# Moving the per-pixel inverse-root chain ahead of the score reductions on the Vector engine, with the GpSimd step held until it ends

A Trainium2 kernel in raw Bass, reviewed for correctness before it was run.

## The reference

~~~python
import numpy as np
import jax
import jax.numpy as jnp
def _softmax(x, axis=-1):
    return jax.nn.softmax(x, axis=axis)
def _gelu(x):
    return jax.nn.gelu(x, approximate=True)
def _silu(x):
    return jax.nn.silu(x)
def _sigmoid(x):
    return jax.nn.sigmoid(x)
def _layernorm(x, axis=-1, eps=1e-5):
    m = jnp.mean(x, axis=axis, keepdims=True)
    v = jnp.var(x, axis=axis, keepdims=True)
    return (x - m) / jnp.sqrt(v + eps)
def _scatter_add(tgt, idx, src, axis=0):
    return tgt.at[idx].add(src)
def _segment_sum(src, seg, n):
    return jax.ops.segment_sum(src, seg, n)
kernel_name = 'mk_metaformer_d2_conv_nchw96_b774d8'
def setup_inputs(seed: int = 0):
    np.random.seed(seed)
    _w = jnp.asarray
    def _rec_inputs():
        import jax
        import jax.numpy as jnp
        _gk = jax.random.key(seed)
        x = -0.0003483 + 1 * jax.random.normal(jax.random.fold_in(_gk, 1), (16, 96, 96, 96), jnp.float32)
        return x
    x = _rec_inputs()
    def _L0_conv_setup():
        import jax, jax.numpy as jnp
        import numpy as np
        K = 3
        def _unfold(x, k):
            n, c, H, W = x.shape
            Lh, Lw = (H // k, W // k)
            p = x.reshape(n, c, Lh, k, Lw, k)
            p = p.transpose(0, 2, 4, 1, 3, 5)
            return p.reshape(n, Lh * Lw, c, k, k)
        def _fold(p, n, Lh, Lw, ch, k):
            p = p.reshape(n, Lh, Lw, ch, k, k)
            p = p.transpose(0, 3, 1, 4, 2, 5)
            return p.reshape(n, ch, Lh * k, Lw * k)
        def _forward(x, w_mask, w_i1, b_i1, w_i2, b_i2, w_l1, b_l1, w_l2, b_l2, w_conv):
            n, c, H, W = x.shape
            k = K
            Lh, Lw = (H // k, W // k)
            L = Lh * Lw
            NL = n * L
            patches = _unfold(x, k).reshape(NL, c, k, k)
            x_norm = jnp.sqrt((patches ** 2).sum(axis=1))
            w_norm = jnp.sqrt((w_mask ** 2).sum(axis=1))
            y = jnp.einsum('ncij,vc->nvij', patches, w_mask)
            y = y / (x_norm[:, None] * w_norm[None, :, None, None])
            flat = y.reshape(NL, -1)
            idx = jnp.argmax(flat, axis=1)
            max_sim = jnp.take_along_axis(flat, idx[:, None], axis=1)
            max_ch = idx // (k * k)
            max_col = idx % (k * k)
            sim_map_max = jnp.take_along_axis(y, jnp.broadcast_to(max_ch[:, None, None, None], (NL, 1, k, k)), axis=1).reshape(NL, k * k)
            x_flat = patches.reshape(NL, c, k * k)
            max_act = jnp.take_along_axis(x_flat, jnp.broadcast_to(max_col[:, None, None], (NL, c, 1)), axis=2)[:, :, 0]
            vc_vec = w_mask[max_ch]
            integrate = max_act * max_sim + vc_vec * (1.0 - max_sim)
            inp = jnp.concatenate([integrate, sim_map_max], axis=1)
            h = jax.nn.leaky_relu(inp @ w_i1.T + b_i1, 0.2)
            vcs = jnp.tanh(h @ w_i2.T + b_i2)
            h1 = jax.nn.relu(vcs @ w_l1.T + b_l1)
            h2 = h1 @ w_l2.T + b_l2
            h2 = h2.reshape(NL, c // k, k, k)
            out_p = jnp.einsum('ncij,oc->noij', h2, w_conv)
            return _fold(out_p, n, Lh, Lw, c, k)
        key = jax.random.key(seed)
        ks = jax.random.split(key, 12)
        n, ch, res, k, vc = (16, 96, 96, 3, 512)
        c_in = ch // k
        l1_out = c_in * k * k
        s = 0.05
        return {'x': jax.random.normal(ks[0], (n, ch, res, res), jnp.float32), 'w_mask': jax.random.normal(ks[1], (vc, ch), jnp.float32) * s, 'w_i1': jax.random.normal(ks[2], (ch * 3, ch + k * k), jnp.float32) * s, 'b_i1': jnp.zeros((ch * 3,), jnp.float32), 'w_i2': jax.random.normal(ks[3], (ch, ch * 3), jnp.float32) * s, 'b_i2': jnp.zeros((ch,), jnp.float32), 'w_l1': jax.random.normal(ks[4], (l1_out // 2, ch), jnp.float32) * s, 'b_l1': jnp.zeros((l1_out // 2,), jnp.float32), 'w_l2': jax.random.normal(ks[5], (l1_out, l1_out // 2), jnp.float32) * s, 'b_l2': jnp.zeros((l1_out,), jnp.float32), 'w_conv': jax.random.normal(ks[6], (ch, c_in), jnp.float32) * s}
    _L0_conv_all = _L0_conv_setup()
    _L0_conv_in = {k: v for k, v in _L0_conv_all.items() if k in ('w_mask', 'w_i1', 'b_i1', 'w_i2', 'b_i2', 'w_l1', 'b_l1', 'w_l2', 'b_l2', 'w_conv', )}
    del _L0_conv_all
    def _L0_ffn_setup():
        import jax, jax.numpy as jnp
        import numpy as np
        def _float_quantize(x, exp_bits, man_bits):
            bias = 2 ** (exp_bits - 1) - 1
            _, e = jnp.frexp(x)
            e = e - 1
            e = jnp.maximum(e, 1 - bias)
            scale = jnp.exp2((e - man_bits).astype(x.dtype))
            q = jnp.round(x / scale) * scale
            max_val = jnp.asarray((2.0 - 2.0 ** (-man_bits)) * 2.0 ** bias, x.dtype)
            q = jnp.where(jnp.abs(q) > max_val, jnp.sign(q) * jnp.inf, q)
            return jnp.where(x == 0, jnp.zeros_like(x), q)
        EXP_MUL, MAN_MUL = (5, 2)
        EXP_ACC, MAN_ACC = (5, 10)
        q_mul = lambda x: _float_quantize(x, EXP_MUL, MAN_MUL)
        q_acc = lambda x: _float_quantize(x, EXP_ACC, MAN_ACC)
        def _qlinear(x, W, b):
            y = q_acc(jnp.einsum('bsk,nk->bsn', q_mul(x), q_mul(W)))
            return q_acc(y + q_mul(b))
        key = jax.random.key(seed)
        ks = jax.random.split(key, 5)
        n_embd, hidden = (96, 4 * 96)
        B, S = (16, 4096)
        s_in = 1.0 / np.sqrt(n_embd)
        s_h = 1.0 / np.sqrt(hidden)
        return {'x': jax.random.normal(ks[0], (B, S, n_embd), jnp.float32), 'W1': jax.random.normal(ks[1], (hidden, n_embd), jnp.float32) * s_in, 'b1': jax.random.normal(ks[2], (hidden,), jnp.float32) * s_in, 'W2': jax.random.normal(ks[3], (n_embd, hidden), jnp.float32) * s_h, 'b2': jax.random.normal(ks[4], (n_embd,), jnp.float32) * s_h}
    _L0_ffn_all = _L0_ffn_setup()
    _L0_ffn_in = {k: v for k, v in _L0_ffn_all.items() if k in ('W1', 'b1', 'W2', 'b2', )}
    del _L0_ffn_all
    def _L1_conv_setup():
        import jax, jax.numpy as jnp
        import numpy as np
        K_CONST = 2.0
        KERNEL = 5
        ALPHA = 0.0001
        BETA = 0.75
        key = jax.random.key(seed)
        x = jax.random.normal(key, (16, 96, 224, 224), dtype=jnp.float32)
        return {'x': x}
    _L1_conv_all = _L1_conv_setup()
    _L1_conv_in = {k: v for k, v in _L1_conv_all.items() if k in ()}
    del _L1_conv_all
    def _L1_ffn_setup():
        import jax, jax.numpy as jnp
        import numpy as np
        def _float_quantize(x, exp_bits, man_bits):
            bias = 2 ** (exp_bits - 1) - 1
            _, e = jnp.frexp(x)
            e = e - 1
            e = jnp.maximum(e, 1 - bias)
            scale = jnp.exp2((e - man_bits).astype(x.dtype))
            q = jnp.round(x / scale) * scale
            max_val = jnp.asarray((2.0 - 2.0 ** (-man_bits)) * 2.0 ** bias, x.dtype)
            q = jnp.where(jnp.abs(q) > max_val, jnp.sign(q) * jnp.inf, q)
            return jnp.where(x == 0, jnp.zeros_like(x), q)
        EXP_MUL, MAN_MUL = (5, 2)
        EXP_ACC, MAN_ACC = (5, 10)
        q_mul = lambda x: _float_quantize(x, EXP_MUL, MAN_MUL)
        q_acc = lambda x: _float_quantize(x, EXP_ACC, MAN_ACC)
        def _qlinear(x, W, b):
            y = q_acc(jnp.einsum('bsk,nk->bsn', q_mul(x), q_mul(W)))
            return q_acc(y + q_mul(b))
        key = jax.random.key(seed)
        ks = jax.random.split(key, 5)
        n_embd, hidden = (96, 4 * 96)
        B, S = (16, 4096)
        s_in = 1.0 / np.sqrt(n_embd)
        s_h = 1.0 / np.sqrt(hidden)
        return {'x': jax.random.normal(ks[0], (B, S, n_embd), jnp.float32), 'W1': jax.random.normal(ks[1], (hidden, n_embd), jnp.float32) * s_in, 'b1': jax.random.normal(ks[2], (hidden,), jnp.float32) * s_in, 'W2': jax.random.normal(ks[3], (n_embd, hidden), jnp.float32) * s_h, 'b2': jax.random.normal(ks[4], (n_embd,), jnp.float32) * s_h}
    _L1_ffn_all = _L1_ffn_setup()
    _L1_ffn_in = {k: v for k, v in _L1_ffn_all.items() if k in ('W1', 'b1', 'W2', 'b2', )}
    del _L1_ffn_all
    return {
        "x": x,
        "L0_conv_w_mask": _L0_conv_in["w_mask"],
        "L0_conv_w_i1": _L0_conv_in["w_i1"],
        "L0_conv_b_i1": _L0_conv_in["b_i1"],
        "L0_conv_w_i2": _L0_conv_in["w_i2"],
        "L0_conv_b_i2": _L0_conv_in["b_i2"],
        "L0_conv_w_l1": _L0_conv_in["w_l1"],
        "L0_conv_b_l1": _L0_conv_in["b_l1"],
        "L0_conv_w_l2": _L0_conv_in["w_l2"],
        "L0_conv_b_l2": _L0_conv_in["b_l2"],
        "L0_conv_w_conv": _L0_conv_in["w_conv"],
        "L0_ffn_W1": _L0_ffn_in["W1"],
        "L0_ffn_b1": _L0_ffn_in["b1"],
        "L0_ffn_W2": _L0_ffn_in["W2"],
        "L0_ffn_b2": _L0_ffn_in["b2"],
        "L1_ffn_W1": _L1_ffn_in["W1"],
        "L1_ffn_b1": _L1_ffn_in["b1"],
        "L1_ffn_W2": _L1_ffn_in["W2"],
        "L1_ffn_b2": _L1_ffn_in["b2"],
    }
def reference(x, L0_conv_w_mask, L0_conv_w_i1, L0_conv_b_i1, L0_conv_w_i2, L0_conv_b_i2, L0_conv_w_l1, L0_conv_b_l1, L0_conv_w_l2, L0_conv_b_l2, L0_conv_w_conv, L0_ffn_W1, L0_ffn_b1, L0_ffn_W2, L0_ffn_b2, L1_ffn_W1, L1_ffn_b1, L1_ffn_W2, L1_ffn_b2):
    import jax
    import jax.numpy as jnp
    def _L0_conv_ref(x, w_mask, w_i1, b_i1, w_i2, b_i2, w_l1, b_l1, w_l2, b_l2, w_conv):
        import jax, jax.numpy as jnp
        import numpy as np
        K = 3
        def _unfold(x, k):
            n, c, H, W = x.shape
            Lh, Lw = (H // k, W // k)
            p = x.reshape(n, c, Lh, k, Lw, k)
            p = p.transpose(0, 2, 4, 1, 3, 5)
            return p.reshape(n, Lh * Lw, c, k, k)
        def _fold(p, n, Lh, Lw, ch, k):
            p = p.reshape(n, Lh, Lw, ch, k, k)
            p = p.transpose(0, 3, 1, 4, 2, 5)
            return p.reshape(n, ch, Lh * k, Lw * k)
        def _forward(x, w_mask, w_i1, b_i1, w_i2, b_i2, w_l1, b_l1, w_l2, b_l2, w_conv):
            n, c, H, W = x.shape
            k = K
            Lh, Lw = (H // k, W // k)
            L = Lh * Lw
            NL = n * L
            patches = _unfold(x, k).reshape(NL, c, k, k)
            x_norm = jnp.sqrt((patches ** 2).sum(axis=1))
            w_norm = jnp.sqrt((w_mask ** 2).sum(axis=1))
            y = jnp.einsum('ncij,vc->nvij', patches, w_mask)
            y = y / (x_norm[:, None] * w_norm[None, :, None, None])
            flat = y.reshape(NL, -1)
            idx = jnp.argmax(flat, axis=1)
            max_sim = jnp.take_along_axis(flat, idx[:, None], axis=1)
            max_ch = idx // (k * k)
            max_col = idx % (k * k)
            sim_map_max = jnp.take_along_axis(y, jnp.broadcast_to(max_ch[:, None, None, None], (NL, 1, k, k)), axis=1).reshape(NL, k * k)
            x_flat = patches.reshape(NL, c, k * k)
            max_act = jnp.take_along_axis(x_flat, jnp.broadcast_to(max_col[:, None, None], (NL, c, 1)), axis=2)[:, :, 0]
            vc_vec = w_mask[max_ch]
            integrate = max_act * max_sim + vc_vec * (1.0 - max_sim)
            inp = jnp.concatenate([integrate, sim_map_max], axis=1)
            h = jax.nn.leaky_relu(inp @ w_i1.T + b_i1, 0.2)
            vcs = jnp.tanh(h @ w_i2.T + b_i2)
            h1 = jax.nn.relu(vcs @ w_l1.T + b_l1)
            h2 = h1 @ w_l2.T + b_l2
            h2 = h2.reshape(NL, c // k, k, k)
            out_p = jnp.einsum('ncij,oc->noij', h2, w_conv)
            return _fold(out_p, n, Lh, Lw, c, k)
        return _forward(x, w_mask, w_i1, b_i1, w_i2, b_i2, w_l1, b_l1, w_l2, b_l2, w_conv)
    def _L0_ffn_ref(x, W1, b1, W2, b2):
        import jax, jax.numpy as jnp
        import numpy as np
        def _float_quantize(x, exp_bits, man_bits):
            bias = 2 ** (exp_bits - 1) - 1
            _, e = jnp.frexp(x)
            e = e - 1
            e = jnp.maximum(e, 1 - bias)
            scale = jnp.exp2((e - man_bits).astype(x.dtype))
            q = jnp.round(x / scale) * scale
            max_val = jnp.asarray((2.0 - 2.0 ** (-man_bits)) * 2.0 ** bias, x.dtype)
            q = jnp.where(jnp.abs(q) > max_val, jnp.sign(q) * jnp.inf, q)
            return jnp.where(x == 0, jnp.zeros_like(x), q)
        EXP_MUL, MAN_MUL = (5, 2)
        EXP_ACC, MAN_ACC = (5, 10)
        q_mul = lambda x: _float_quantize(x, EXP_MUL, MAN_MUL)
        q_acc = lambda x: _float_quantize(x, EXP_ACC, MAN_ACC)
        def _qlinear(x, W, b):
            y = q_acc(jnp.einsum('bsk,nk->bsn', q_mul(x), q_mul(W)))
            return q_acc(y + q_mul(b))
        h = jax.nn.relu(_qlinear(x, W1, b1))
        y = _qlinear(h, W2, b2)
        return y
    def _L1_conv_ref(x):
        import jax, jax.numpy as jnp
        import numpy as np
        K_CONST = 2.0
        KERNEL = 5
        ALPHA = 0.0001
        BETA = 0.75
        s = jnp.sum(x * x, axis=1, keepdims=True)
        w = jnp.ones((1, 1, KERNEL, KERNEL), dtype=x.dtype)
        y = jax.lax.conv_general_dilated(s, w, window_strides=(1, 1), padding='SAME', dimension_numbers=('NCHW', 'OIHW', 'NCHW'))
        return x / (K_CONST + ALPHA * y) ** BETA
    def _L1_ffn_ref(x, W1, b1, W2, b2):
        import jax, jax.numpy as jnp
        import numpy as np
        def _float_quantize(x, exp_bits, man_bits):
            bias = 2 ** (exp_bits - 1) - 1
            _, e = jnp.frexp(x)
            e = e - 1
            e = jnp.maximum(e, 1 - bias)
            scale = jnp.exp2((e - man_bits).astype(x.dtype))
            q = jnp.round(x / scale) * scale
            max_val = jnp.asarray((2.0 - 2.0 ** (-man_bits)) * 2.0 ** bias, x.dtype)
            q = jnp.where(jnp.abs(q) > max_val, jnp.sign(q) * jnp.inf, q)
            return jnp.where(x == 0, jnp.zeros_like(x), q)
        EXP_MUL, MAN_MUL = (5, 2)
        EXP_ACC, MAN_ACC = (5, 10)
        q_mul = lambda x: _float_quantize(x, EXP_MUL, MAN_MUL)
        q_acc = lambda x: _float_quantize(x, EXP_ACC, MAN_ACC)
        def _qlinear(x, W, b):
            y = q_acc(jnp.einsum('bsk,nk->bsn', q_mul(x), q_mul(W)))
            return q_acc(y + q_mul(b))
        h = jax.nn.relu(_qlinear(x, W1, b1))
        y = _qlinear(h, W2, b2)
        return y
    def _gn(v, G=32, eps=1e-5):
        B_, C_, H_, W_ = v.shape
        g = v.reshape(B_, G, C_ // G, H_, W_)
        m = jnp.mean(g, axis=(2, 3, 4), keepdims=True)
        s = jnp.var(g, axis=(2, 3, 4), keepdims=True)
        return ((g - m) / jnp.sqrt(s + eps)).reshape(v.shape)
    def _ln_c(v, eps=1e-6):
        m = jnp.mean(v, axis=1, keepdims=True)
        s = jnp.var(v, axis=1, keepdims=True)
        return (v - m) / jnp.sqrt(s + eps)
    def _ln_t(v, eps=1e-5):
        m = jnp.mean(v, axis=-1, keepdims=True)
        s = jnp.var(v, axis=-1, keepdims=True)
        return (v - m) / jnp.sqrt(s + eps)
    def _to_tokens(v):
        B_, C_, H_, W_ = v.shape
        return v.reshape(B_, C_, H_ * W_).transpose(0, 2, 1)
    def _from_tokens(t, like):
        B_, C_, H_, W_ = like.shape
        return t.transpose(0, 2, 1).reshape(B_, C_, H_, W_)
    x = x + _L0_conv_ref(_ln_c(x), L0_conv_w_mask, L0_conv_w_i1, L0_conv_b_i1, L0_conv_w_i2, L0_conv_b_i2, L0_conv_w_l1, L0_conv_b_l1, L0_conv_w_l2, L0_conv_b_l2, L0_conv_w_conv)
    t = _to_tokens(x)
    t = t + _L0_ffn_ref(_ln_t(t), L0_ffn_W1, L0_ffn_b1, L0_ffn_W2, L0_ffn_b2)
    x = _from_tokens(t, x)
    x = x + _L1_conv_ref(_ln_c(x))
    t = _to_tokens(x)
    t = t + _L1_ffn_ref(_ln_t(t), L1_ffn_W1, L1_ffn_b1, L1_ffn_W2, L1_ffn_b2)
    x = _from_tokens(t, x)
    return x
_drawn_inputs = setup_inputs
def setup_inputs(seed=0):
    import zlib
    import numpy as np
    out = dict(_drawn_inputs(seed))
    spreads = {'L0_conv_b_i1': (0.0, 0.1),
     'L0_conv_b_i2': (0.0, 0.1),
     'L0_conv_b_l1': (0.0, 0.1),
     'L0_conv_b_l2': (0.0, 0.1)}
    factors = {}
    for name, (base, spread) in spreads.items():
        noise = np.random.default_rng([zlib.crc32(name.encode()), seed]).standard_normal(out[name].shape)
        drawn = base * np.exp(spread * noise) if base else spread * noise
        out[name] = jnp.asarray(drawn.astype(out[name].dtype))
    for name, factor in factors.items():
        out[name] = (out[name] * factor).astype(out[name].dtype)
    return out
~~~

## The kernel before

This version passed the check below.

Parts that the change does not touch are left out, as marked.

~~~python
from contextlib import ExitStack
import numpy as np
import concourse.bass as bass
from concourse import mybir
from concourse.alu_op_type import AluOpType as ALU
F32, BF16, F16 = mybir.dt.float32, mybir.dt.bfloat16, mybir.dt.float16
F8, U16, U32 = mybir.dt.float8e5, mybir.dt.uint16, mybir.dt.uint32
ACT = mybir.ActivationFunctionType
AX = mybir.AxisListType
P = 128
K = 3
J = K * K
PC = 32
PR = P // PC
SLOTS = 8
C = 96
V = 512
HID = 384
HC = HID // P
D1 = C + J
M1 = 3
LH = 72
G = 3
GW = J // G * P
XA = 5
YA = 5
UNITS = G + HC * G + 2
TO_E5M2 = float(2 ** 31)
SHIFTS = [(dv, dh) for dv in (0, -1, 1) for dh in (0, -1, 1)]
CROSS = [(dv, dh) for dv in (-1, 1) for dh in (0, -1, 1)]
WINDOW_PARTS = len(SHIFTS) + len(CROSS)
WIN_TURN = 4
PARTS = dict(fs=4, f1=3, f2=2, f3=1, back=0, tail=-1, root2=-2, columns=-10, pre=-11, rear=-12, rtail=-13)
RING = 16
XT = 4
ROOT_SEED = float(0x5F3759DF)
LRN_POLY = np.polynomial.Chebyshev.interpolate(
    lambda w: (2.0 + w) ** -0.75, 6, domain=[0, 25e-4 * C]).convert(kind=np.polynomial.Polynomial).coef
def score_bank(j):
    return (j if j < WIN_TURN else j + 1) % 2
class Chain:
    def __init__(self, eng, sem, per):
# ... lines 43 to 45 left out
    def add(self, *made):
# ... lines 47 to 49 left out
        assert self.per is None or self.done <= self.per
    def wait(self):
        if not isinstance(self.base, int) or self.base + self.done > 0:
            self.eng.wait_ge(self.sem, self.base + self.done)
    def link(self, *made):
        self.add(*made)
        self.wait()
def wait_past(eng, sem, value):
    if not isinstance(value, int) or value > 0:
# ... lines 59 to 63 left out
def build(nc, x_tok, x_chan, wm_in, wi1_in, wi2_in, wl1_in, wl2_in, wconv_in, bmlp_in, ffn_in, shift_in,
          ident_in, iota_in, row_in, table, out):
    NT = x_tok.shape[0]
    NI = NT // SLOTS
    ctx = ExitStack()
    with ctx:
        def sb(name, shape, dt=F32):
            return ctx.enter_context(nc.sbuf_tensor(name, shape, dt))
        def sem(name):
            return ctx.enter_context(nc.semaphore(name))
# ... lines 74 to 121 left out
        junk = sb("junk", [P, 2, J])
        wmean = [sb(f"wmean_{i}", [P, 1]) for i in range(2)]
        wrstd = [sb(f"wrstd_{i}", [P, 1]) for i in range(2)]
        win = [sb(f"win_{i}", [P, C]) for i in range(2)]
        winT = sb("winT", [P, P])
        vtop = sb("vtop", [P, 8])
# ... lines 128 to 131 left out
        dots = sb("dots", [P, J])
        mix = sb("mix", [P, 3])
        wnorm = sb("wnorm", [P, C])
        inp = sb("inp", [P, D1])
        inpT = sb("inpT", [D1, P])
# ... lines 137 to 165 left out
        banks = ctx.enter_context(nc.psum_tensor("banks", [P, 8, 512], F32))
# ... lines 167 to 176 left out
        score_ready, score_taken = sem("score_ready"), sem("score_taken")
        stats_ready, args_ready, root_ready = sem("stats_ready"), sem("args_ready"), sem("root_ready")
        mom_chain, root_chain = sem("moments_pool_chain"), sem("root_vector_chain")
        pick_ready = sem("pick_ready")
# ... lines 181 to 201 left out
        class Step:
            def __init__(self, n, slot, like=None):
# ... lines 204 to 213 left out
                self.stats = k + 4 if any(0 <= known + PARTS[x] < NT for x in ("fs", "f3", "tail")) else None
                self.moments = k + 3 if any(0 <= known + PARTS[x] < NT for x in ("f1", "back", "root2")) else None
                self.windows = n - 1 if known % SLOTS == 1 and self.root2 is not None else None
                self.lrn = n - 1 if known % SLOTS == 2 and 0 <= known - 1 + PARTS["root2"] < NT else None
# ... lines 218 to 277 left out
        def _(pe):
# ... lines 279 to 317 left out
            def score(f1, f2, p, j0, j1):
                if j0 == 0:
                    pe.wait_ge(xc_loaded[p], landed(f1, p))
                for j in range(j0, j1):
                    pe.wait_ge(score_taken, f1 * J + j + (2 if j == WIN_TURN else 1))
                    if j == WIN_TURN + 1 and f2 is not None:
                        pe.wait_ge(vidx_ready, f2 + 1)
                    last = pe.matmul(ps_score[score_bank(j)], xc[p][:, j, :], wcT[:, :], start=True, stop=True)
                    last.then_inc(score_ready, 1)
            def win_turn(f2, p):
                pe.wait_ge(win_loaded, (f2 + 1) * 16)
                wait_past(pe, winT_ready, f2)
                pe.transpose(ps_a[0:C, 0:P], win[p][:, :], ident[:, :]).then_inc(win_turned, 1)
            def win_scores(f1, f2):
                pe.wait_ge(winT_ready, f2 + 1)
                pe.wait_ge(score_taken, NT * J + 2 if f1 is None else f1 * J + WIN_TURN + 1)
                pe.matmul(ps_score[0], winT[:, :], wcT[:, :], start=True, stop=True).then_inc(win_scored, 1)
            def mlp_turn(f3):
# ... lines 336 to 381 left out
            def body(k):
                def scores(j0, j1):
                    if k.f1 is not None:
                        score(k.f1, k.f2, k.q, j0, j1)
                def hidden_units(ffn, tile, first, units):
                    if tile is not None:
                        fill(ffn, tile, G + first, units)
                scores(0, 2)
                if k.tail is not None:
                    fill(ffn0, k.tail, G + HC * G, 2)
# ... lines 392 to 400 left out
                if k.f2 is not None:
                    win_turn(k.f2, k.q)
                scores(2, 3)
                hidden_units(ffn1, k.rear, 0, 2)
                scores(3, WIN_TURN)
                if k.f3 is not None:
                    if k.f2 is not None:
# ... lines 408 to 414 left out
                hidden_units(ffn1, k.rear, 4, 2)
                scores(WIN_TURN, 5)
                hidden_units(ffn1, k.rear, 6, 3)
                if k.f3 is not None:
                    conv(k.f3)
                scores(5, 6)
                scores(6, 7)
                if k.back is not None:
                    fill(ffn0, k.back, 0, G)
                hidden_units(ffn0, k.back, 0, 2)
                scores(7, 8)
                hidden_units(ffn0, k.back, 2, 2)
                window_sums(k, 0, 5)
                scores(8, J)
                hidden_units(ffn0, k.back, 4, 2)
                window_sums(k, 5, 10)
# ... lines 431 to 436 left out
        def _(act):
# ... lines 438 to 491 left out
            def body(k):
# ... lines 493 to 530 left out
                if k.back is not None:
                    act.wait_ge(root_ready, k.moments + 1)
                    act.wait_ge(x1_ready, k.back + 1)
                    norm(ffn0, x1[k.p], roots[k.p][:, 0, :], nb1)
# ... lines 535 to 546 left out
        def _(dve):
# ... lines 548 to 564 left out
            dve.wait_ge(w_loaded, 16 * 15)
            w.link(nc.vector.tensor_copy(ident_b[:, :], ident[:, :]),
                   nc.vector.tensor_copy(w1q8[:], w1raw[:], saturate=False), nc.vector.tensor_copy(w2q8[:], w2raw[:], saturate=False),
                   nc.vector.tensor_copy(b1q8[:], b1raw[:], saturate=False), nc.vector.tensor_copy(b2q8[:], b2raw[:], saturate=False),
                   nc.vector.tensor_tensor(wsq[:], wm[:], wm[:], ALU.mult))
            w.link(nc.vector.tensor_copy(w1q[0:C], w1q8[:]), nc.vector.tensor_copy(w2q[:], w2q8[:]),
                   nc.vector.tensor_copy(b1q[:], b1q8[:]), nc.vector.tensor_copy(b2q[:], b2q8[:]),
                   nc.vector.tensor_copy(wtab[:, :, 0:C], wm[:]),
                   nc.vector.tensor_reduce(wsum[:, 0, :], wsq[:], AX.X, ALU.add))
            nc.vector.memset(junk[:], 0.0).then_inc(consts, 1)
            dve.wait_ge(w_root_ready, 1)
            w.link(nc.vector.tensor_tensor(wsum[:, 2, :], wsum[:, 1, :], wsum[:, 1, :], ALU.mult))
            w.link(nc.vector.tensor_tensor(wsum[:, 2, :], wsum[:, 2, :], wsum[:, 0, :], ALU.mult))
            w.link(nc.vector.tensor_scalar(wsum[:, 2, :], wsum[:, 2, :], -0.5, 1.5, ALU.mult, ALU.add))
            w.link(nc.vector.tensor_tensor(wsum[:, 1, :], wsum[:, 1, :], wsum[:, 2, :], ALU.mult))
            for q in range(V // P):
                last = nc.vector.tensor_scalar(wsq[:, q, :], wm[:, q, :], wsum[:, 1, q:q + 1], None, ALU.mult)
            w.link(last)
            w.link(nc.vector.tensor_reduce(wsum[:, 2, :], wsq[:], AX.X, ALU.add))
            w.link(nc.vector.tensor_scalar(wsum[:, 3, :], wsum[:, 2, :], -1.0 / C, None, ALU.mult))
            for q in range(V // P):
                last = nc.vector.tensor_scalar(wtab[:, q, C:2 * C], wsq[:, q, :], wsum[:, 3, q:q + 1], None, ALU.add)
# ... lines 587 to 590 left out
            def inverse_root(chain, x, y, t, xh):
# ... lines 592 to 595 left out
                for _ in range(3):
                    chain.wait()
                    chain.add(nc.vector.tensor_tensor(t, y, y, ALU.mult))
                    yield
                    chain.wait()
                    chain.add(nc.vector.tensor_tensor(t, t, xh, ALU.mult))
                    yield
                    chain.wait()
                    chain.add(nc.vector.scalar_tensor_tensor(out=y, in0=t, scalar=1.5, in1=y, op0=ALU.add,
                                                             op1=ALU.mult))
                    yield
            def pixel_roots(k):
                dve.wait_ge(args_ready, k.moments + 1)
                if k.back is not None:
                    wait_past(dve, ffn0.x8_ready, k.back)
                rc.begin(k.moments)
                flat = lambda b: b[:, :, :].rearrange("p a j -> p (a j)")
                y = flat(roots[k.p])
                yield from inverse_root(rc, flat(args), y, rtmp[:, 0, :], rtmp[:, 1, :])
                rc.wait()
                nc.vector.scalar_tensor_tensor(out=nb1[:, :], in0=mom[k.p][:, 0, :], scalar=-1.0,
                                               in1=roots[k.p][:, 0, :], op0=ALU.mult,
                                               op1=ALU.mult).then_inc(root_ready, 1)
                yield
            def group_stats(which, src, between):
                hold(dve, passed["vector"])
                for j in range(J):
                    last = nc.vector.bn_stats(st3[:, which, j, :], src[:, j, :])
                    run(between, 1)
                return last
            def score_max(f1, p, j0, j1):
                for j in range(j0, j1):
                    dve.wait_ge(score_ready, f1 * J + j + 1)
                    nc.vector.tensor_reduce(mx[p][:, j:j + 1], ps_score[score_bank(j)], AX.X,
                                            ALU.max).then_inc(score_taken, 1)
            f1c = Chain(dve, f1_chain, 5)
            def select(f1, p):
                dve.wait_ge(score_taken, (f1 + 1) * J + 2)
                dve.wait_ge(root_ready, f1 + 1)
                f1c.begin(f1)
                f1c.add(nc.vector.tensor_tensor(sim[p][:, :], mx[p][:, :], roots[p][:, 3, :], ALU.mult))
                yield
                f1c.wait()
                hold(dve, passed["vector"])
                f1c.add(nc.vector.max(top[p][:, :], sim[p][:, :]))
                yield
                f1c.wait()
                hold(dve, passed["vector"])
                f1c.add(nc.vector.max_index(jidx[:, :], top[p][:, :], sim[p][:, :]))
                yield
                f1c.wait()
                wait_past(dve, win_loaded, f1 * 16)
                hold(dve, passed["vector"])
                nc.vector.tensor_tensor(xrow[:, :], jidx[:, 0:1], row_base[:, f1:f1 + 1] if isinstance(f1, int) else
                                        row_base[:, bass.ds(f1, 1)], ALU.add).then_inc(xrow_ready, 1)
                f1c.add(nc.vector.tensor_copy(jf[:, :], jidx[:, 0:1]))
                yield
                f1c.wait()
                f1c.add(nc.vector.tensor_scalar(pick[p][:, :], iota[:, :], jf[:, 0:1], None, ALU.is_equal))
                yield
                f1c.wait()
                nc.vector.scalar_tensor_tensor(out=junk[:, 0, :], in0=pick[p][:, :], scalar=1.0, in1=mom[p][:, 1, :],
                                               op0=ALU.mult, op1=ALU.mult, accum_out=wmean[p][:, 0:1])
                nc.vector.scalar_tensor_tensor(out=junk[:, 1, :], in0=pick[p][:, :], scalar=1.0, in1=roots[p][:, 1, :],
                                               op0=ALU.mult, op1=ALU.mult,
                                               accum_out=wrstd[p][:, 0:1]).then_inc(pick_ready, 1)
                yield
            f2c, f3c = Chain(dve, f2_chain, 1), Chain(dve, f3_chain, 4)
            def win_vector(f2, between):
                dve.wait_ge(win_scored, f2 + 1)
                hold(dve, passed["vector"])
                f2c.begin(f2)
                f2c.add(nc.vector.max(vtop[:, :], ps_score[0]))
                next(between, None)
                f2c.wait()
                hold(dve, passed["vector"])
                nc.vector.max_index(vidx[:, :], vtop[:, :], ps_score[0]).then_inc(vidx_ready, 1)
                next(between, None)
            def mlp_input(f3, q):
                top_q = top[q][:, 0:1]
                dve.wait_ge(prod_dot_ready, f3 + 1)
                dve.wait_ge(pick_ready, f3 + 1)
                dve.wait_ge(win_loaded, (f3 + 1) * 16)
                f3c.begin(f3)
                f3c.link(nc.vector.tensor_reduce(dots[:, :], half_dot[:, :, :], AX.X, ALU.add),
                         nc.vector.tensor_scalar(mix[:, 0:1], wrstd[q][:, 0:1], top_q, None, ALU.mult),
                         nc.vector.tensor_scalar(mix[:, 1:2], top_q, -1.0, 1.0, ALU.mult, ALU.add))
                nc.vector.tensor_tensor(inp[:, C:D1], dots[:, :], roots[q][:, 3, :], ALU.mult)
                f3c.link(nc.vector.tensor_scalar(wnorm[:, :], win[q][:, :], wmean[q][:, 0:1], mix[:, 0:1],
                                                 ALU.subtract, ALU.mult))
                nc.vector.scalar_tensor_tensor(out=inp[:, 0:C], in0=wrow[:, 0:C], scalar=mix[:, 1:2],
                                               in1=wnorm[:, :], op0=ALU.mult, op1=ALU.add).then_inc(inp_ready, 1)
            def leaky(f2):
                dve.wait_ge(z1_ready, f2 + 1)
                nc.vector.scalar_tensor_tensor(out=h[:].rearrange("c m p -> c (m p)"), in0=z1[:, :], scalar=0.2,
                                               in1=z1[:, :], op0=ALU.mult, op1=ALU.max).then_inc(h_ready, 1)
            def residual1(f2, q):
                dve.wait_ge(conv_made, f2 + 1)
                wait_past(dve, x2_ready, f2 - 1)
                x_in = at(xt, f2 & XT - 1)
                for bank, j0, j1 in ((ps_a, 0, YA), (ps_b, YA, J)):
                    last = nc.vector.tensor_tensor(x1[q][:, j0:j1, :].rearrange("p j c -> p (j c)"),
                                                   x_in[:, j0:j1, :].rearrange("p j c -> p (j c)"),
                                                   bank[:, 0:(j1 - j0) * C], ALU.add)
                last.then_inc(x1_ready, 1)
            def hidden(ffn, tile, between):
                def relu(c):
                    dve.wait_ge(ffn.taken, tile * UNITS + 2 + G + (c + 1) * G)
                    nc.vector.tensor_scalar(ffn.hid[:, c, :], ffn.hid[:, c, :], b1q[:, ffn.layer, c:c + 1], 0.0,
                                            ALU.add, ALU.max).then_inc(ffn.rounded, 1)
                def round_up(c):
                    dve.wait_ge(ffn.rounded, tile * HC + c + 1)
                    bits = ffn.hid[:, c, :].bitcast(U16)
                    nc.vector.tensor_scalar(bits, bits, TO_E5M2, TO_E5M2, ALU.add,
                                            ALU.subtract).then_inc(ffn.hid_ready, 1)
                relu(0)
                run(between, 1)
                for c in range(1, HC):
                    relu(c)
                    run(between, 1)
                    round_up(c - 1)
                    run(between, 1)
                round_up(HC - 1)
            def lrn_columns(n, pre):
                flat = lambda b: b[:, :, :].rearrange("p s j -> p (s j)")
                alpha, beta, rstd, bias = (flat(b) for b in cols_i)
                w, t, rg, arg, xh = (lbuf[:, i, :] for i in range(5))
                dve.wait_ge(box_made, n + 1)
                if pre is not None:
                    wait_past(dve, cols_ready, pre + 1)
                lc.begin(n)
                nc.vector.tensor_scalar(w, ps_b[:, 0:SLOTS * J], 1e-4, None,
                                        ALU.mult).then_inc(box_ready, 1)
                yield
                dve.wait_ge(box_ready, n + 1)
                lc.add(nc.vector.tensor_scalar(t, w, float(LRN_POLY[-1]), None, ALU.mult))
                yield
                for c in LRN_POLY[-2:0:-1]:
                    lc.wait()
                    lc.add(nc.vector.scalar_tensor_tensor(out=t, in0=t, scalar=float(c), in1=w, op0=ALU.add,
                                                          op1=ALU.mult))
                    yield
                lc.wait()
                lc.add(nc.vector.scalar_tensor_tensor(out=rg, in0=t, scalar=float(LRN_POLY[0]), in1=flat(rstd_i),
                                                      op0=ALU.add, op1=ALU.mult))
                yield
                lc.wait()
                lc.add(nc.vector.tensor_scalar(alpha, rg, 1.0, None, ALU.add),
                       nc.vector.scalar_tensor_tensor(out=beta, in0=flat(mean_i), scalar=-1.0, in1=rg,
                                                      op0=ALU.mult, op1=ALU.mult))
                yield
                lc.wait()
                lc.add(nc.vector.tensor_tensor(t, alpha, alpha, ALU.mult))
                yield
                lc.wait()
                lc.add(nc.vector.tensor_tensor(arg, t, flat(var_i), ALU.mult))
                yield
                lc.wait()
                lc.add(nc.vector.tensor_scalar(arg, arg, 1e-5, None, ALU.add))
                yield
                lc.wait()
                yield from inverse_root(lc, arg, rstd, t, xh)
                lc.wait()
                assert lc.done == lc.per
                nc.vector.scalar_tensor_tensor(out=bias, in0=flat(mean_i), scalar=-1.0, in1=rstd, op0=ALU.mult,
                                               op1=ALU.mult).then_inc(lrn_ready, 1)
                yield
            def run(between, count=None):
                while count != 0 and next(between, "end") != "end":
                    count = None if count is None else count - 1
            def body(k):
                between = pixel_roots(k) if k.moments is not None else iter(())
                def scores(j0, j1, links=0):
                    for j in range(j0, j1):
                        if k.f1 is not None:
                            score_max(k.f1, k.p, j, j + 1)
                        run(between, links)
                factors = lrn_columns(k.lrn, k.pre) if k.lrn is not None else iter(())
                run(factors, 1)
                if k.f3 is not None:
                    mlp_input(k.f3, k.p)
                scores(0, 1, 2)
                scores(1, 2, 2)
                if k.f3 is not None:
                    leaky(k.f3)
                scores(2, WIN_TURN, 1)
                if k.fs is not None:
                    dve.wait_ge(xt_loaded[k.p], landed(k.fs, k.p))
                    last = group_stats(1, at(xt, k.fs & XT - 1), between)
                if k.f2 is not None:
                    win_vector(k.f2, between)
                run(between)
                between = factors
                scores(WIN_TURN, 5, 2)
                if k.tail is not None:
                    dve.wait_ge(x2_ready, k.tail + 1)
                    last = group_stats(2, at(x2, k.tail & RING - 1), between)
                if k.rear is not None:
                    hidden(ffn1, k.rear, between)
                scores(5, 7, 1)
                if k.f3 is not None:
                    residual1(k.f3, k.q)
                scores(7, 8)
                if k.f3 is not None:
                    dve.wait_ge(x1_ready, k.f3 + 1)
                    last = group_stats(0, x1[k.q], between)
                run(between)
                if k.stats is not None:
                    last.then_inc(stats_ready, 1)
                scores(8, J)
                between = select(k.f1, k.p) if k.f1 is not None else iter(())
                if k.back is not None:
                    hidden(ffn0, k.back, between)
                run(between)
            steps(dve, body)
        @block.gpsimd
        def _(pool):
            tt = nc.gpsimd.tensor_tensor
            for stored in x4_stored:
                nc.gpsimd.sem_inc(stored, 16)
            pool.wait_ge(consts, 1)
            tt(wsum[:, 1, :], wsum[:, 0, :], pow_half[:, 0:V // P], ALU.pow).then_inc(w_root_ready, 1)
            MOMENTS = 9
            mc = Chain(pool, mom_chain, MOMENTS)
            def moments(tile, p):
                pool.wait_ge(stats_ready, tile + 1)
                wait_past(pool, root_ready, tile)
                mc.begin(tile)
                of = lambda i: st3[:, :, :, i]
                t = [mtmp[:, i, :, :] for i in range(3)]
                mc.link(tt(t[0], of(1), of(4), ALU.subtract), tt(t[1], of(1), of(4), ALU.add),
                        tt(t[2], of(2), of(5), ALU.add))
                mc.link(tt(t[0], t[0], t[0], ALU.mult), tt(mom[p][:, :, :], t[1], half[:, :, :], ALU.mult))
                mc.link(tt(t[0], t[0], c24[:, :, :], ALU.mult))
                mc.link(tt(ss3[:, :, :], t[0], t[2], ALU.add))
                mc.link(tt(var3[:, :, :], ss3[:, :, :], inv_c[:, :, :], ALU.mult))
                hold(pool, passed["pool"])
                mc.add(nc.gpsimd.tensor_copy(args[:, 3, :], ss3[:, 1, :]))
                tt(args[:, 0:3, :], var3[:, :, :], eps[:, :, :], ALU.add).then_inc(args_ready, 1)
            def gather_pixel(f1, p):
                pool.wait_ge(xrow_ready, f1 + 1)
                wait_past(pool, inp_ready, f1 - 1)
                hold(pool, passed["pool"])
                nc.gpsimd.indirect_dma_start(
                    out=win[p][:, :], out_offset=None, in_=x_tok.rearrange("t p j c -> (t p j) c"),
                    in_offset=bass.IndirectOffsetOnAxis(ap=xrow[:, 0:1], axis=0)).then_inc(win_loaded, 16)
            def gather(f2):
                pool.wait_ge(vidx_ready, f2 + 1)
                wait_past(pool, inp_ready, f2)
                hold(pool, passed["pool"])
                nc.gpsimd.indirect_dma_start(
                    out=wrow[:, :], out_offset=None, in_=table[:, :],
                    in_offset=bass.IndirectOffsetOnAxis(ap=vidx[:, 0:1], axis=0)).then_inc(wrow_loaded, 16)
            def dot_product(f2):
                pool.wait_ge(wrow_loaded, (f2 + 1) * 16)
                hold(pool, passed["pool"])
                unit = wrow[:, C:2 * C].rearrange("p (o c) -> p o c", o=1).broadcast_to([P, J, C])
                tt(prod_dot[:, :, :], at(xt, f2 & XT - 1), unit, ALU.mult).then_inc(dot_chain, 1)
                pool.wait_ge(dot_chain, f2 + 1)
                tt(half_dot[:, :, :], prod_dot[:, :, 0:C // 2], prod_dot[:, :, C // 2:C],
                   ALU.add).then_inc(prod_dot_ready, 1)
            def ffn_output(ffn, tile, x, dst, ready):
                pool.wait_ge(ffn.taken, (tile + 1) * UNITS + 2)
                wait_past(pool, ready, tile)
                b2 = b2q[:, ffn.layer, :].rearrange("p (o c) -> p o c", o=1).broadcast_to([P, J, C])
                tt(ffn.f[:, :, :], ffn.y[:, :, :], b2, ALU.add).then_inc(ffn.f_ready, 1)
                pool.wait_ge(ffn.f_ready, tile + 2)
                hold(pool, passed["pool"])
                tt(dst, x, ffn.f[:, :, :], ALU.add).then_inc(ready, 1)
            def tile_columns(k):
                pool.wait_ge(lrn_ready, k.columns_image + 1)
                wait_past(pool, ffn1.x8_ready, k.columns - 1)
                hold(pool, passed["pool"])
                for i in range(4):
                    last = nc.gpsimd.tensor_copy(cols[k.p][:, i, :], at(cols_i[i], k.columns & SLOTS - 1))
                last.then_inc(cols_ready, 1)
            def lrn_rest(k):
                pool.wait_ge(cols_ready, k.pre + 1)
                wait_past(pool, x4_ready, k.pre - XT + 1)
                hold(pool, passed["pool"])
                n = J - XA
                alpha, beta = (cols[k.q][:, i, XA:J].rearrange("p (j o) -> p j o", o=1).broadcast_to([P, n, C])
                               for i in range(2))
                x3_rest = x3[:, k.pre3, XA:J, :]
                tt(x3_rest, at(x2, k.pre & RING - 1)[:, XA:J, :], alpha, ALU.mult).then_inc(x3_chain, 1)
                pool.wait_ge(x3_chain, k.pre + 1)
                tt(x3_rest, x3_rest, beta, ALU.add).then_inc(x3_rest_ready, 1)
            r2c = Chain(pool, root2_chain, 2)
            def keep_root2(k):
                pool.wait_ge(root_ready, k.moments + 1)
                wait_past(pool, lrn_ready, k.root2_image)
                hold(pool, passed["pool"])
                r2c.begin(k.root2)
                slot = k.root2 & SLOTS - 1
                r = roots[k.p][:, 2, :]
                r2c.add(tt(r2[:, :], r, r, ALU.mult))
                nc.gpsimd.tensor_copy(at(mean_i, slot), mom[k.p][:, 2, :])
                nc.gpsimd.tensor_copy(at(var_i, slot), var3[:, 2, :])
                nc.gpsimd.tensor_copy(at(rstd_i, slot), r)
                r2c.wait()
                hold(pool, passed["pool"])
                r2c.link(tt(at(sq_i, slot), ss3[:, 2, :], r2[:, :], ALU.mult))
            lp = Chain(pool, lrn_pool, 11)
            def window_parts(n):
                lp.begin(n)
                s = sq_i[:, :, :].rearrange("p s j -> p (s j)")
                hold(pool, passed["pool"])
                s3 = s.rearrange("p (m j) -> p m j", j=K)
                own, left, right = (row[:, i, :].rearrange("p (m j) -> p m j", j=K) for i in range(3))
                col = lambda a, j: a[:, :, j:j + 1]
                lp.link(tt(col(right, 2), col(s3, 0), col(s3, 1), ALU.add),
                        tt(col(left, 0), col(s3, 1), col(s3, 2), ALU.add),
                        nc.gpsimd.tensor_copy(col(left, 1), col(s3, 2)),
                        nc.gpsimd.tensor_copy(col(right, 1), col(s3, 0)))
                lp.link(*[tt(col(own, j), col(right, 2), col(s3, 2), ALU.add) for j in range(K)])
                r3 = row[:, :, :].rearrange("p h (m i j) -> p h m i j", i=K, j=K)
                w3 = win9[:, :, :].rearrange("p (v h) (m i j) -> p v h m i j", v=3, i=K, j=K)
                line = lambda i: r3[:, :, :, i, :]
                part = lambda v, i: w3[:, v, :, :, i, :]
                lp.link(tt(part(2, 2), line(0), line(1), ALU.add),
                        tt(part(1, 0), line(1), line(2), ALU.add),
                        nc.gpsimd.tensor_copy(part(1, 1), line(2)),
                        nc.gpsimd.tensor_copy(part(2, 1), line(0)))
                tt(part(0, 0), part(2, 2), line(2), ALU.add)
                tt(part(0, 1), part(2, 2), line(2), ALU.add)
                tt(part(0, 2), part(2, 2), line(2), ALU.add).then_inc(win9_ready, 1)
            def body(k):
                if k.tail is not None:
                    ffn_output(ffn0, k.tail, x1[k.q][:, :, :], at(x2, k.tail & RING - 1), x2_ready)
                if k.rtail is not None:
                    pool.wait_ge(x4_stored[k.q], landed(k.rtail, k.q))
                    ffn_output(ffn1, k.rtail, x3[:, k.rtail3], x4[k.q][:, :, :], x4_ready)
                if k.pre is not None:
                    lrn_rest(k)
                if k.f2 is not None:
                    gather(k.f2)
                if k.windows is not None:
                    keep_root2(k)
                    window_parts(k.windows)
                if k.f2 is not None:
                    dot_product(k.f2)
                if k.root2 is not None and k.windows is None:
                    keep_root2(k)
                if k.columns is not None:
                    tile_columns(k)
                if k.stats is not None:
                    moments(k.stats, k.q)
                if k.f1 is not None:
                    gather_pixel(k.f1, k.p)
            nc.gpsimd.memset(row[:], 0.0)
            nc.gpsimd.memset(win9[:], 0.0).then_inc(zeroed, 1)
            pool.wait_ge(zeroed, 1)
            pool.wait_ge(table_stored, 16)
            steps(pool, body)
    return nc
_WEIGHTS = ("w_mask", "w_i1", "b_i1", "w_i2", "b_i2", "w_l1", "b_l1", "w_l2", "b_l2", "w_conv")
def shift_matrices():
    m = np.zeros((P, len(SHIFTS) + len(CROSS), P), np.float32)
    for r in range(PR):
        for c in range(PC):
            for i, (dv, dh) in enumerate(SHIFTS):
                if 0 <= r + dv < PR and 0 <= c + dh < PC:
                    m[(r + dv) * PC + c + dh, i, r * PC + c] = 1
            for i, (dv, dh) in enumerate(CROSS):
                if not 0 <= r + dv < PR and 0 <= c + dh < PC:
                    m[(r + dv) % PR * PC + c + dh, len(SHIFTS) + i, r * PC + c] = 1
    return m
def layouts(a):
    a = {k: np.asarray(v) for k, v in a.items()}
    n = a["x"].shape[0]
    x = a["x"].reshape(n, C, SLOTS, PR, K, PC, K)
    w = {k: a["L0_conv_" + k] for k in _WEIGHTS}
    c32 = C // K
    wl2 = np.concatenate([w["w_l2"].reshape(c32, J, 2 * LH), w["b_l2"].reshape(c32, J, 1)], 2)
    bmlp = np.zeros((C, M1 + 3), np.float32)
    bmlp[:, 0:M1] = w["b_i1"].reshape(M1, C).T
    bmlp[:, M1] = w["b_i2"]
    bmlp[0:LH, M1 + 1:] = w["b_l1"].reshape(2, LH).T
    both = lambda f: np.stack([f(a[f"L{i}_ffn_W1"], a[f"L{i}_ffn_b1"], a[f"L{i}_ffn_W2"], a[f"L{i}_ffn_b2"])
                               for i in range(2)], 1)
    d = {
        "x_tok": x.transpose(0, 2, 3, 5, 4, 6, 1).reshape(n * SLOTS, P, J, C),
        "x_chan": x.transpose(0, 2, 1, 4, 6, 3, 5).reshape(n * SLOTS, C, J, P),
        "wm": w["w_mask"],
        "wi1": w["w_i1"].T,
        "wi2": w["w_i2"].T.reshape(M1, C, C).transpose(1, 0, 2),
        "wl1": w["w_l1"].T,
        "wl2": wl2,
        "wconv": w["w_conv"].T,
        "bmlp": bmlp,
        "w1": both(lambda w1, b1, w2, b2: w1.T),
        "w2": both(lambda w1, b1, w2, b2: w2.T.reshape(HC, P, C).transpose(1, 0, 2)),
        "b1": both(lambda w1, b1, w2, b2: b1.reshape(HC, P).T),
        "b2": both(lambda w1, b1, w2, b2: np.repeat(b2[None], P, 0)),
        "shift": shift_matrices(),
        "ident": np.eye(P, dtype=np.float32),
        "row": (np.arange(n * SLOTS) * P * J + np.arange(P)[:, None] * J).astype(np.float32),
        "iota": np.repeat(np.arange(J, dtype=np.float32)[None], P, 0),
    }
    return {k: np.ascontiguousarray(v) for k, v in d.items()}
def kernel(**inputs):
# ... lines 997 to 1000 left out
    ap = {k: nc.dram_tensor(k + "_in", v.shape, F32, kind="ExternalInput").ap() for k, v in arrays.items()}
    tiles = arrays["x_tok"].shape[0]
    table = nc.dram_tensor("vector_table", (V, 2 * C), F32, kind="Internal").ap()
    out = nc.dram_tensor("out_tok", (tiles, P, J, C), F32, kind="ExternalOutput").ap()
# ... lines 1005 to 1011 left out
~~~

## The change

The Newton chain that turns pixel moments into inverse roots was spread across the first score reductions of each step. It now starts inside `mlp_input`, where two of its links fill the gaps between dependent small operations, and it is drained before the first score is reduced. GpSimd waits for the roots at the top of its step, so that its elementwise work does not compete with this latency-bound chain. ScalarE then gets its normalisation factors earlier.

~~~diff
--- before.py
+++ after.py
@@ -670,9 +670,9 @@
                 f2c.wait()
                 hold(dve, passed["vector"])
                 nc.vector.max_index(vidx[:, :], vtop[:, :], ps_score[0]).then_inc(vidx_ready, 1)
                 next(between, None)
-            def mlp_input(f3, q):
+            def mlp_input(f3, q, between):
                 top_q = top[q][:, 0:1]
                 dve.wait_ge(prod_dot_ready, f3 + 1)
                 dve.wait_ge(pick_ready, f3 + 1)
                 dve.wait_ge(win_loaded, (f3 + 1) * 16)
@@ -680,10 +680,13 @@
                 f3c.link(nc.vector.tensor_reduce(dots[:, :], half_dot[:, :, :], AX.X, ALU.add),
                          nc.vector.tensor_scalar(mix[:, 0:1], wrstd[q][:, 0:1], top_q, None, ALU.mult),
                          nc.vector.tensor_scalar(mix[:, 1:2], top_q, -1.0, 1.0, ALU.mult, ALU.add))
                 nc.vector.tensor_tensor(inp[:, C:D1], dots[:, :], roots[q][:, 3, :], ALU.mult)
-                f3c.link(nc.vector.tensor_scalar(wnorm[:, :], win[q][:, :], wmean[q][:, 0:1], mix[:, 0:1],
-                                                 ALU.subtract, ALU.mult))
+                run(between, 1)
+                f3c.add(nc.vector.tensor_scalar(wnorm[:, :], win[q][:, :], wmean[q][:, 0:1], mix[:, 0:1],
+                                                ALU.subtract, ALU.mult))
+                run(between, 1)
+                f3c.wait()
                 nc.vector.scalar_tensor_tensor(out=inp[:, 0:C], in0=wrow[:, 0:C], scalar=mix[:, 1:2],
                                                in1=wnorm[:, :], op0=ALU.mult, op1=ALU.add).then_inc(inp_ready, 1)
             def leaky(f2):
                 dve.wait_ge(z1_ready, f2 + 1)
@@ -772,20 +775,19 @@
                         run(between, links)
                 factors = lrn_columns(k.lrn, k.pre) if k.lrn is not None else iter(())
                 run(factors, 1)
                 if k.f3 is not None:
-                    mlp_input(k.f3, k.p)
-                scores(0, 1, 2)
-                scores(1, 2, 2)
+                    mlp_input(k.f3, k.p, between)
+                run(between)
+                scores(0, 2)
                 if k.f3 is not None:
                     leaky(k.f3)
-                scores(2, WIN_TURN, 1)
+                scores(2, WIN_TURN)
                 if k.fs is not None:
                     dve.wait_ge(xt_loaded[k.p], landed(k.fs, k.p))
                     last = group_stats(1, at(xt, k.fs & XT - 1), between)
                 if k.f2 is not None:
                     win_vector(k.f2, between)
-                run(between)
                 between = factors
                 scores(WIN_TURN, 5, 2)
                 if k.tail is not None:
                     dve.wait_ge(x2_ready, k.tail + 1)
@@ -919,8 +921,10 @@
                 tt(part(0, 0), part(2, 2), line(2), ALU.add)
                 tt(part(0, 1), part(2, 2), line(2), ALU.add)
                 tt(part(0, 2), part(2, 2), line(2), ALU.add).then_inc(win9_ready, 1)
             def body(k):
+                if k.moments is not None:
+                    pool.wait_ge(root_ready, k.moments + 1)
                 if k.tail is not None:
                     ffn_output(ffn0, k.tail, x1[k.q][:, :, :], at(x2, k.tail & RING - 1), x2_ready)
                 if k.rtail is not None:
                     pool.wait_ge(x4_stored[k.q], landed(k.rtail, k.q))
~~~

## The check

The check is the build for the chip, then a run in the instruction-level simulator with its race detector on. The run must end, and the outputs must be finite and agree with the reference within bounds. The ways it can end:

A. it passes
B. a data race: two accesses to the same memory (SBUF, PSUM or DRAM) that nothing orders, a PSUM bank conflict among them
C. a semaphore race: a wait that different increments can meet, or an increment or clear that is not ordered with a wait and can change what the wait sees
D. deadlock or hang: instructions wait on each other for ever, whether the build finds the cycle, the simulator stops, or the run times out
E. NaN or inf turns up in an output or on the way
F. wrong values: finite, but they differ from the reference by more than the check allows
G. a read of memory that was never written or still holds another tile's data, or an access out of bounds
H. the build refuses the kernel: no space, an operand or instruction that the hardware rules do not allow, or a check of the builder such as low-precision accumulation
I. the chip stops the program with an error

## The review, before the run

**Roots overwritten after their last reader (least trusted place).** `mlp_input(k.f3, k.p, between)` reads `roots[q][:, 3, :]` with q = k.p. That is tile k+1's row, written at step k-2. `pixel_roots(k)` rewrites all of `roots[k.p]` through `y = flat(roots[k.p])`.
- Previously the whole of `mlp_input`, including a completion wait after `wnorm`, came before the chain.
- Now `run(between, 1)` directly follows the `tensor_tensor` into `inp[:, C:D1]`, and no wait on that instruction lies between.
- The reader is still earlier in program order on the same engine, and no other instruction of `mlp_input` reads `roots`. So this is a same-engine write after read.
- The Trainium skill's VectorE page reports stale data for same-engine read-after-write, and says the next operation is normally held until the pipe empties. A later write therefore should not overtake an earlier read. The values are right, and only a detector that demands a semaphore here would object.

**Other readers of the early writes.**
- GpSimd `keep_root2` read `roots[k.p]` at step k-2. `dve.wait_ge(args_ready, k.moments + 1)` is met by `moments` at step k-1, later in GpSimd order.
- ScalarE's norm reads `roots[..][:, 0, :]` and `nb1`. `wait_past(dve, ffn0.x8_ready, k.back)` covers the norm of step k-1. At step NT, where `k.back` is None, `hidden(ffn0, ...)` of step NT-1 has already waited on `ffn0.taken`, which follows that norm.
- `args`: the GpSimd rewrite waits on `root_ready >= tile`, with tile = k+4 = `k.moments + 1`. Unchanged.
- `st3`: the args wait now falls earlier, still before every `bn_stats` of the step.

**Chain counts.** `f3c` has per = 4. The first link adds 3 and `wnorm` adds 1, so `f3c.wait()` before the last operation waits for all 4, covering the `wnorm` read. `rc` keeps its own semaphore and link order. Interleaving the two cannot satisfy either wait wrongly.

**Deadlock.** GpSimd step k now opens with `pool.wait_ge(root_ready, k.moments + 1)`. Before that increment, DVE step k waits for:
- `box_made` and `cols_ready >= pre+1`: GpSimd wrote tile k-11 at step k-1, and the window sums belong to the preceding step.
- `prod_dot_ready >= k+2`: `dot_product(k.f2)` at step k-1 handled tile k+1.
- `pick_ready` and `win_loaded` for tile k+1: produced by step k-2 work.
- `args_ready >= k+4`: `moments(k.stats)` of step k-1, where stats = (k-1)+4 = k+3.
- `x8_ready >= k`: ScalarE step k-1.

None of these needs GpSimd step k. `inp_ready`, which `gather` waits for, comes before `root_ready`. PE can issue two scores ahead and then waits for DVE, but nothing before the roots waits on PE's step k.

**Edge steps.** `stats` at step k-1 exists exactly when `moments` exists at step k (k+3, k, k-2), so no wait lacks its increment. At k = -3 the wait is for 1 and DVE supplies 1. Without `k.f3`, `run(between)` still drains the chain. Without moments, `between` is an empty iterator and GpSimd does not wait.

**Semaphore overshoot.** The next `root_ready` increment needs `args_ready` from GpSimd's own step k, so the new wait can only be met by the intended increment.

**Remaining control flow.** With links = 0, `run` issues nothing. `group_stats(1, ...)` and `win_vector` tolerate an exhausted generator. Dropping the later `run(between)` is safe because the chain has already drained. `factors` is assigned before `scores(WIN_TURN, 5, 2)` as before.

**PSUM, shapes, numerics.** Score banks, `ps_a`, `ps_b`, operands and arithmetic are unchanged. No new allocation and no unwritten read appears.

A 0.68, B 0.21, C 0.02, D 0.05, E 0.005, F 0.015, G 0.01, H 0.01, I 0.00.

Forecast: A

## The result

The version failed with a data race.

~~~text
RaceCondition: Single-core race (core 0)
WRITE(roots_1) without proper synchronization with prior op READ(roots_1) which is DVE instruction #134, but this WRITE is only synchronized with DVE instructions through #133.
Prior Instruction I-11592 : DVE TensorTensor wait:S[f3_vector_chain]>=3 out=[dt.float32@inp_set+96:[[105, 128], [1, 9]]] in=[dt.float32@dots_set:[[9, 128], [1, 9]], dt.float32@roots_1_set+27:[[36, 128], [1, 9]]] op=AluOpType.mult 
Current Instruction I-11594 : DVE TensorScalarPtr wait:S[args_ready]>=3 out=[dt.int32@roots_1_set:[[36, 128], [1, 36]]] in=[dt.int32@args_set:[[36, 128], [1, 36]], -0.5, 1597463007] op0=AluOpType.mult reverse0=False op1=AluOpType.add reverse1=False apply_transpose=False is_tensor_scalar_addr=False is_scalar_tensor_tensor=False is_tensor_tensor_scan=False negate_second_output=False  update:S[root_vector_chain]++1
~~~

## The repair

A later version passed the same check. Against the failing version:

~~~diff
--- before.py
+++ after.py
@@ -654,19 +654,19 @@
                 f1c.add(nc.vector.tensor_scalar(pick[p][:, :], iota[:, :], jf[:, 0:1], None, ALU.is_equal))
                 yield
                 f1c.wait()
                 nc.vector.scalar_tensor_tensor(out=junk[:, 0, :], in0=pick[p][:, :], scalar=1.0, in1=mom[p][:, 1, :],
                                                op0=ALU.mult, op1=ALU.mult, accum_out=wmean[p][:, 0:1])
                 nc.vector.scalar_tensor_tensor(out=junk[:, 1, :], in0=pick[p][:, :], scalar=1.0, in1=roots[p][:, 1, :],
                                                op0=ALU.mult, op1=ALU.mult,
                                                accum_out=wrstd[p][:, 0:1]).then_inc(pick_ready, 1)
                 yield
-            f2c, f3c = Chain(dve, f2_chain, 1), Chain(dve, f3_chain, 4)
+            f2c, f3c = Chain(dve, f2_chain, 1), Chain(dve, f3_chain, 5)
             def win_vector(f2, between):
                 dve.wait_ge(win_scored, f2 + 1)
                 hold(dve, passed["vector"])
                 f2c.begin(f2)
                 f2c.add(nc.vector.max(vtop[:, :], ps_score[0]))
                 next(between, None)
                 f2c.wait()
                 hold(dve, passed["vector"])
                 nc.vector.max_index(vidx[:, :], vtop[:, :], ps_score[0]).then_inc(vidx_ready, 1)
@@ -674,24 +674,23 @@
             def mlp_input(f3, q, between):
                 top_q = top[q][:, 0:1]
                 dve.wait_ge(prod_dot_ready, f3 + 1)
                 dve.wait_ge(pick_ready, f3 + 1)
                 dve.wait_ge(win_loaded, (f3 + 1) * 16)
                 f3c.begin(f3)
                 f3c.link(nc.vector.tensor_reduce(dots[:, :], half_dot[:, :, :], AX.X, ALU.add),
                          nc.vector.tensor_scalar(mix[:, 0:1], wrstd[q][:, 0:1], top_q, None, ALU.mult),
                          nc.vector.tensor_scalar(mix[:, 1:2], top_q, -1.0, 1.0, ALU.mult, ALU.add))
-                nc.vector.tensor_tensor(inp[:, C:D1], dots[:, :], roots[q][:, 3, :], ALU.mult)
+                f3c.add(nc.vector.tensor_tensor(inp[:, C:D1], dots[:, :], roots[q][:, 3, :], ALU.mult),
+                        nc.vector.tensor_scalar(wnorm[:, :], win[q][:, :], wmean[q][:, 0:1], mix[:, 0:1],
+                                                ALU.subtract, ALU.mult))
+                f3c.wait()
                 run(between, 1)
-                f3c.add(nc.vector.tensor_scalar(wnorm[:, :], win[q][:, :], wmean[q][:, 0:1], mix[:, 0:1],
-                                                ALU.subtract, ALU.mult))
-                run(between, 1)
-                f3c.wait()
                 nc.vector.scalar_tensor_tensor(out=inp[:, 0:C], in0=wrow[:, 0:C], scalar=mix[:, 1:2],
                                                in1=wnorm[:, :], op0=ALU.mult, op1=ALU.add).then_inc(inp_ready, 1)
             def leaky(f2):
                 dve.wait_ge(z1_ready, f2 + 1)
                 nc.vector.scalar_tensor_tensor(out=h[:].rearrange("c m p -> c (m p)"), in0=z1[:, :], scalar=0.2,
                                                in1=z1[:, :], op0=ALU.mult, op1=ALU.max).then_inc(h_ready, 1)
             def residual1(f2, q):
                 dve.wait_ge(conv_made, f2 + 1)
                 wait_past(dve, x2_ready, f2 - 1)
~~~

## Which parts matter

Each of these was run through the same check:

- only the part of the repair at lines 663 to 663 (from `f2c, f3c = Chain(dve, f2_chain, 1), Chain(dve, f3_chain, 4)`) of the failing version: failed with a data race, as before
- only the part of the repair at lines 683 to 688 (from `nc.vector.tensor_tensor(inp[:, C:D1], dots[:, :], roots[q][:, 3, :], A`) of the failing version: was refused by the build ("AssertionError:  /   line 222, in steps: body(Step(0, slot)) /   line 778, in body: mlp_input(k.f3, k.p, between)")

## Why

**The fault.** In `mlp_input` the failing version has these lines in this order:

- `nc.vector.tensor_tensor(inp[:, C:D1], dots[:, :], roots[q][:, 3, :], ALU.mult)`, which reads `roots[q]` and increments no semaphore.
- `run(between, 1)`, which issues the first link of `pixel_roots(k)`.

That link writes `roots[k.p]` through `y = flat(roots[k.p])`. The call is `mlp_input(k.f3, k.p, between)`, so q is k.p and both instructions touch one buffer. The link waits for GpSimd (`dve.wait_ge(args_ready, k.moments + 1)`) and, where `k.back` is not None, on `ffn0.x8_ready`. No wait between the two covers the completion of the read.

**The message.** The prior instruction is that read. It takes 9 elements at offset 27, row 3 of `roots_1`, and writes `inp_set+96`. The current instruction writes all 36 elements. Its immediates are -0.5 and 1597463007, which is 0x5F3759DF, the value of `ROOT_SEED`.

The last Vector wait on its own work was `f3_vector_chain` >= 3, for the three linked instructions before the read. The detector therefore counts Vector instructions through #133 as finished, and the read is #134.

The wait `args_ready` >= 3 means `k.moments` is 2. With `self.moments = k + 3` that is k = -1. The value 3 on the f3 chain fits tile 0 there, though the body of `begin` is left out.

**Why the earlier version passed.** `wnorm` went through `f3c.link`, which waits for its completion. The read stood just before `wnorm` in the same queue. The root chain began only after `mlp_input` had ended, so that wait lay between read and write, although the read itself was not counted. The change replaced `link` by `add` and a later `wait`, and put two chain links in front of that wait. It thus moved the write before the wait that had covered the read.

**The repair.** It puts the read into `f3c.add` beside `wnorm` and calls `f3c.wait()` before the remaining `run(between, 1)`. Vector now waits for the read to complete before it issues the write. This is real ordering, not a way to quiet the detector.

The count goes from 4 to 5 because five instructions now increment the chain per tile. The part runs agree:

- The count alone still races, since no wait has moved.
- The body alone is refused with an `AssertionError` raised under the `mlp_input` call in `body`. This fits `assert self.per is None or self.done <= self.per` with 5 against 4.

The two parts are needed together in this form. A smaller repair should also do: leave the read uncounted and the count at 4, and place `f3c.wait()` after the `wnorm` add and before any `run(between, 1)`. That is the ordering of the version that passed. Not run.

**What has nothing to do with it.** The repair leaves these in place and the check passes:

- the GpSimd wait `pool.wait_ge(root_ready, k.moments + 1)`;
- the drain `run(between)` before the scores;
- `scores(0, 2)` and `scores(2, WIN_TURN)` without links.

The repair also drops the second `run(between, 1)`. Nothing shows whether that link, placed after a wait, would be refused.

**Not settled.** The run stopped at the race, so it does not show whether the values would have agreed. With the count alone at 5 and only four increments per tile, later waits might also have failed. No run reached that point.

## On a chip

Nothing shown settles whether it does harm on a chip. The Trainium skill's page "VectorE: DVE Perf Modes" measures stale data for same-engine reads after writes without a semaphore and says the gap between operations is no data-visibility fence, but it measures no write after a read; by the code, a write that did overtake the read would put wrong similarities into `inp[:, C:D1]`.

## The review in hindsight

The review named the very pair that failed, called it the least trusted place, and saw that the completion wait after `wnorm` no longer came before the chain. It then chose A, with 0.21 on B.

The step that went wrong is the weight the forecast put on "A later write therefore should not overtake an earlier read. The values are right, and only a detector that demands a semaphore here would object." The check runs with a race detector on, so the question was what that detector accepts. The forecast leaned, without evidence, on its accepting program order within one engine. Nothing shown refutes the quoted claim about the values.

The kernel gave a hint against this, though the waits quoted here order reads after writes. It waits on its own engine's increments: `dve.wait_ge(box_ready, n + 1)` after an instruction of the same engine, and `chain.wait()` before each Newton link. The support drawn from the VectorE page was also thin, since that page says the gap is not a data-visibility fence.

The deadlock section holds up: the repair keeps the new GpSimd wait, and the check passes. The chain-count section agrees with the code, but the repair changed the count, so the passing run does not test it.

## What to carry to other kernels

When work is interleaved into a sequence on the same engine, list every buffer the inserted work writes and find the wait that covers the last earlier read of it; check its earlier writes, and the buffers the inserted work reads, as well. An instruction without an increment of its own may be covered only by the wait on a later neighbour, so moving that wait later, or moving a write ahead of it, can uncover the read. In this run the race detector did not take program order on the Vector engine as ordering for a write after a read. When an instruction joins a counted chain, raise the per-trip count with it.
